# Multi-head cross-attention with residual and layer normalisation over eight batches

A Trainium2 kernel in raw Bass, and a series of changes to it. Each change is traced through the code, then its result is given.

Each engine has its own block, and counted semaphores order them. The tensor engine first folds the query and key weights of eight heads into `A` (`fold_A`) and, within the first four steps, the value and output weights into `C` (`fold_C`); the scalar engine takes the high part of each product from PSUM and the vector engine the remainder. There are thirty-two steps, one per batch and head pair: scores, softmax, context and output products run as a pipeline in which `LAG` and `OUT_LAG` separate the stages. The middle batches run in a `Fori` on each engine, with unrolled steps before and after. Loads and stores go mainly through the sync queue, with the first `wq_raw` tiles on the scalar queue.

## The inputs

The reference program's inputs, by name, type and shape:

~~~text
x: float32 [8, 256, 256]
ctx_768: float32 [8, 256, 192]
mask_BxS2_if1: int32 [8, 256]
L0_xattn_Wq: float32 [256, 2048]
L0_xattn_Wk: float32 [192, 2048]
L0_xattn_Wv: float32 [192, 2048]
L0_xattn_Wo: float32 [2048, 256]
L0_xattn_gamma: float32 [256]
L0_xattn_beta: float32 [256]
~~~

## The kernel

This version passes the check below. Parts that the changes do not touch are left out, as marked.

~~~python
from contextlib import ExitStack
import numpy as np
import concourse.bass as bass
from concourse import mybir
F32 = mybir.dt.float32
F32R = mybir.dt.float32r
I32 = mybir.dt.int32
ALU = mybir.AluOpType
ACT = mybir.ActivationFunctionType
P = 128
B = 8
S = 256
KV = 256
H = 8
D = 256
DI = 256
DL = 192
EPS = 1e-5
SCALE = 1.0 / D ** 0.5
UP = DL - P
PAIRS = H // 2
STEPS = B * PAIRS
QT = S // P
KT = KV // P
IT = DI // P
DT = D // P
PW = 2 * P + 2 * UP
MASKED = -3.0e38
WARMING = 4
LAG = 3
OUT_LAG = LAG + 1
SQ = 32
SQUARES = KV // SQ
ROWS = P // SQ
APART = 16
def attention_kernel(nc, xT, x, ctxT, ctx, mask, wqT, wkT, wvT, wo, gamma, beta, out, scratch):
    es = ExitStack()
    with es:
        def sb(name, shape, dt=F32):
            return es.enter_context(nc.sbuf_tensor(name, shape, dt))
        def bank(name, shape):
            return es.enter_context(nc.psum_tensor(name, shape, F32))
        def sem(name):
            return es.enter_context(nc.semaphore(name))
        wq_raw = sb("wq_raw", [P, H * DT, DI])
        wk_raw = sb("wk_raw", [P, H * DT, DL])
        wv_raw = sb("wv_raw", [P, H * DT, DL])
        wo_raw = sb("wo_raw", [P, H * DT, DI])
        A_hi = sb("A_hi", [P, IT, PAIRS * PW], F32R)
        A_lo = sb("A_lo", [P, IT, PAIRS * PW], F32R)
        ctxL_hi = sb("ctxL_hi", [P, KT, P], F32R)
        ctxL_lo = sb("ctxL_lo", [P, KT, P], F32R)
# ... lines 53 to 57 left out
        eps_col = sb("eps_col", [P, QT])
        power_col = sb("power_col", [P, QT])
        gL_hi = sb("gL_hi", [P, 2, S + APART], F32R)[:, :, 0:S]
        gL_lo = sb("gL_lo", [P, 2, S + APART], F32R)[:, :, 0:S]
        gU = sb("gU", [P, 2, S + APART], F32R)[:, :, 0:S]
        xT_hi = sb("xT_hi", [P, IT, S], F32R)
        xT_lo = sb("xT_lo", [P, IT, S], F32R)
        ctxT_hi = sb("ctxT_hi", [P, 2, KV], F32R)
        ctxT_lo = sb("ctxT_lo", [P, 2, KV], F32R)
        CL_hi = sb("CL_hi", [P, H, DI], F32R)
        CL_lo = sb("CL_lo", [P, H, DI], F32R)
        CU_hi = sb("CU_hi", [P, PAIRS, DI], F32R)
        CU_lo = sb("CU_lo", [P, PAIRS, DI], F32R)
        pT_hi = [sb(f"pT_hi{n}", [P, KT, 2, S], F32R) for n in range(2)]
        pT_lo = [sb(f"pT_lo{n}", [P, KT, 2, S], F32R) for n in range(2)]
        gamma_sb = sb("gamma_sb", [P, DI])
        beta_sb = sb("beta_sb", [P, DI])
        ident = sb("ident", [P, P])
        zeros = sb("zeros", [P, DI])
        xT_raw = sb("xT_raw", [P, IT, S])
        ctxT_raw = sb("ctxT_raw", [P, 2, KV])
        ctx_raw = sb("ctx_raw", [P, KT, DL])
        mask_raw = sb("mask_raw", [P, KV], I32)
        mask_low = sb("mask_low", [P, KV])
        mask_bias = sb("mask_bias", [P, KV])
        x_res = sb("x_res", [P, QT, DI])
        neg_scores = sb("neg_scores", [P, 2 * QT, KV])
        probs = [sb(f"probs{n}", [P, 2 * QT, KV]) for n in range(2)]
        squares = sb("squares", [P, SQUARES, 2 * QT, SQ])
        pT_raw = [sb(f"pT_raw{n}", [P, KT, ROWS, 2 * QT, SQ]) for n in range(2)]
        tU_moved = sb("tU_moved", [P, S])
        tU = sb("tU", [P, S])
        y = sb("y", [P, QT, DI])
        y_scaled = sb("y_scaled", [P, QT, DI])
        y_out = sb("y_out", [P, QT, DI])
        y_last = neg_scores[:, 0:QT, :]
        stats = sb("stats", [P, QT, 6])
# ... lines 95 to 99 left out
        rstd = sb("rstd", [P, QT])
        score_bank = [bank("score_bank0", [P, QT, KV]), bank("score_bank1", [P, QT, KV])]
        tL_bank = bank("tL_bank", [P, 2, S])
        tU_bank = bank("tU_bank", [P, 2, S])
        gL_bank = bank("gL_bank", [P, 2, S])
        gU_bank = bank("gU_bank", [P, 2, S])
        out_bank = bank("out_bank", [P, QT, DI])
        spare_bank = bank("spare_bank", [P, 2, S])
        fold_banks = [spare_bank, out_bank, tL_bank, tU_bank]
        def fold_C_banks(j):
            n = (0, 1, 1, 0)[j]
            return fold_banks[2 * n], fold_banks[2 * n + 1]
        pT_banks = [gL_bank, gU_bank]
        def places(name, t):
            if not (isinstance(t, int) and t == STEPS - 2):
                return {"tL": (tL_bank, tL_hi[:], tL_lo[:]),
                        "tU": (tU_bank, tU_hi[:], tU_lo[:])}[name]
            return {"tL": (score_bank[0], xT_hi[:], xT_lo[:]),
                    "tU": (score_bank[1], gU[:, 0, :], gU[:, 1, :])}[name]
        def output(t, q):
            if q == 0 and isinstance(t, int) and t >= STEPS - PAIRS:
                return spare_bank[:].rearrange("p a c -> p (a c)")[:, 0:DI]
            return out_bank[:, q, :]
        q_head_in = [sem(f"q_head_in{h}") for h in range(2)]
        q_weights_in = {j: sem(f"q_weights_in{j}") for j in range(1, PAIRS)}
        o_weights_in = [sem(f"o_weights_in{j}") for j in range(PAIRS)]
        affine_in = sem("affine_in")
        xT_in = sem("xT_in")
        ctxT_in = sem("ctxT_in")
        ctx_in = sem("ctx_in")
        mask_in = sem("mask_in")
        x_res_in = sem("x_res_in")
        out_stored = sem("out_stored")
        constants = sem("constants")
        zeros_made = sem("zeros_made")
        A_product = sem("A_product")
        A_hi_done = sem("A_hi_done")
        A_split = sem("A_split")
        C_product = sem("C_product")
        C_hi_done = sem("C_hi_done")
        C_split = sem("C_split")
        xT_hi_done = sem("xT_hi_done")
# ... lines 142 to 177 left out
        def batch_of(src, b):
            if isinstance(b, int):
                return src[b]
            return src[bass.ds(b, 1)].rearrange("o p a c -> p (o a) c")
        @block.sync
        def _(sp):
            def load_xT(b):
                sp.dma_start(xT_raw[:], batch_of(xT, b)).then_inc(xT_in, 16)
            def load_ctxT(b):
                sp.dma_start(ctxT_raw[:], batch_of(ctxT, b)).then_inc(ctxT_in, 16)
            def load_ctx(b):
                sp.dma_start(ctx_raw[:], batch_of(ctx, b)).then_inc(ctx_in, 16)
            def load_x_res(b):
                sp.dma_start(x_res[:], batch_of(x, b)).then_inc(x_res_in, 16)
            def load_mask(b):
                src = mask[b:b + 1] if isinstance(b, int) else mask[bass.ds(b, 1)]
                sp.dma_start(mask_raw[:], src.broadcast_to((P, KV))).then_inc(mask_in, 16)
            def store_out(b):
                sp.wait_ge(y_out_done, QT * b + QT)
                sp.dma_start(batch_of(out, b), y_out[:]).then_inc(out_stored, 16)
            sp.sem_inc(out_stored, 16)
            for j in range(PAIRS):
                if j > 0:
                    tiles = slice(2 * j * DT, 2 * (j + 1) * DT)
                    sp.dma_start(wk_raw[:, tiles], wkT[:, tiles]).then_inc(q_weights_in[j], 16)
                    sp.dma_start(wq_raw[:, tiles], wqT[:, tiles]).then_inc(q_weights_in[j], 16)
                else:
                    for h in range(2):
                        tiles = slice(h * DT, (h + 1) * DT)
                        sp.dma_start(wk_raw[:, tiles], wkT[:, tiles]).then_inc(q_head_in[h], 16)
                    load_xT(0)
            load_ctxT(0)
            load_mask(0)
            load_ctx(0)
            for j in range(PAIRS):
                tiles = slice(2 * j * DT, 2 * (j + 1) * DT)
                sp.dma_start(wv_raw[:, tiles], wvT[:, tiles]).then_inc(o_weights_in[j], 16)
                sp.dma_start(wo_raw[:, tiles], wo[:, tiles]).then_inc(o_weights_in[j], 16)
            load_x_res(0)
            sp.dma_start(gamma_sb[:], gamma.broadcast_to((P, DI))).then_inc(affine_in, 16)
            sp.dma_start(beta_sb[:], beta.broadcast_to((P, DI))).then_inc(affine_in, 16)
            def load_ahead(b):
                sp.wait_ge(xT_split, b)
                load_xT(b)
                sp.wait_ge(ctxT_split, b)
                load_ctxT(b)
                sp.wait_ge(mask_lowered, b)
                load_mask(b)
            def load_ctx_ahead(b):
                sp.wait_ge(ctx_split, 2 * b)
                load_ctx(b)
            def load_residual(b):
                sp.wait_ge(out_bank_read, b + 1)
                load_x_res(b)
            def carry_squares(t, j, raw_free=True):
                sp.wait_ge(squares_done, 2 * t + 2)
                sp.dma_start(scratch[j].rearrange("i c k jj r -> (i c) (k jj r)"),
                             squares[:].rearrange("p s n r -> p (s n r)")).then_inc(squares_stored, 16)
                sp.wait_ge(squares_stored, 16 * t + 16)
                if raw_free:
                    sp.wait_ge(pT_split, 2 * (t - 2) + 2)
                for jj in range(ROWS):
                    sp.dma_start(pT_raw[j % 2][SQ * jj:SQ * (jj + 1)].rearrange("c k i n r -> c k i (n r)"),
                                 scratch[j][:, :, :, jj, :].rearrange("i c k r -> c k i r")).then_inc(pT_in[j % 2], 16)
# ... lines 242 to 247 left out
            carry_squares(4, 0)
            with sp.Fori(1, B - 1) as b:
                load_ahead(b + 1)
                carry_squares(PAIRS * b + 1, 1)
# ... lines 252 to 254 left out
                load_residual(b)
                carry_squares(PAIRS * b + 4, 0)
                store_out(b - 1)
            carry_squares(STEPS - 3, 1)
            load_residual(B - 1)
            store_out(B - 2)
            for q in range(QT):
                sp.wait_ge(y_out_done, QT * (B - 1) + 1 + q)
                sp.dma_start(out[B - 1][:, q, :], y_last[:, q, :]).then_inc(out_stored, 16)
            sp.wait_ge(out_stored, 16 * (B + QT))
        @block.tensor
        def _(pe):
            def split_products(into, pairs, first=True, last=True, shared=False):
                for n, (stationary, moving) in enumerate(pairs):
                    ins = nc.tensor.matmul(into, stationary, moving, start=first and n == 0,
                                           stop=last and n == len(pairs) - 1, skip_group_check=shared)
                return ins
            def fold_A(h):
                if h < 2:
                    pe.wait_ge(q_head_in[h], 32)
                elif h % 2 == 0:
                    pe.wait_ge(q_weights_in[h // 2], 32)
                if h >= len(fold_banks):
                    pe.wait_ge(A_split, 2 * (h - len(fold_banks)) + 2)
                dst = fold_banks[h % len(fold_banks)][:].rearrange("p a c -> p (a c)")
                for i in range(IT):
                    for d in range(DT):
                        ins = nc.tensor.matmul(dst[:, i * DL:(i + 1) * DL],
                                               wq_raw[:, h * DT + d, i * P:(i + 1) * P],
                                               wk_raw[:, h * DT + d, :], start=d == 0, stop=d == DT - 1)
                ins.then_inc(A_product, 1)
            def fold_C(j):
                pe.wait_ge(o_weights_in[j], 32)
                if j == 0:
                    pe.wait_ge(A_split, 2 * H)
                if j >= 2:
                    pe.wait_ge(C_split, 2 * (PAIRS - 1 - j) + 2)
                lower, upper = fold_C_banks(j)
                for hh in range(2):
                    h = 2 * j + hh
                    for d in range(DT):
                        ins = nc.tensor.matmul(lower[:, hh, :], wv_raw[:, h * DT + d, 0:P],
                                               wo_raw[:, h * DT + d, :], start=d == 0, stop=d == DT - 1)
                ins.then_inc(C_product, 1)
                for hh in range(2):
                    h = 2 * j + hh
                    for d in range(DT):
                        ins = nc.tensor.matmul(upper[hh * UP:(hh + 1) * UP, 0, :],
                                               wv_raw[:, h * DT + d, P:DL],
                                               wo_raw[:, h * DT + d, :], start=d == 0, stop=d == DT - 1)
                ins.then_inc(C_product, 1)
            def query_products(t, j, b):
                if j == 0:
                    pe.wait_ge(xT_split, b + 1)
                col = j * PW
                def tile(into, at):
                    pairs = []
                    for i in range(IT):
                        hi, lo = A_hi[:, i, at:at + P], A_lo[:, i, at:at + P]
                        pairs += [(hi, xT_hi[:, i, :]), (hi, xT_lo[:, i, :]), (lo, xT_hi[:, i, :])]
                    return split_products(into, pairs)
# ... lines 316 to 318 left out
            def scores(t, j, b, heads=(0, 1)):
                if j == 0:
                    pe.wait_ge(ctxT_split, b + 1)
                for hh in heads:
                    if hh == 0:
                        pe.wait_ge(g_hi_done, 3 * t + 3)
                        pe.wait_ge(g_split, 3 * t + 2)
                    for q in range(QT):
                        rows = slice(q * P, (q + 1) * P)
# ... lines 328 to 331 left out
                        if hh == 0 and q == 0:
                            pe.wait_ge(g_split, 3 * t + 3)
                        ins = split_products(score_bank[hh][:, q, :], [(lo, ctxT_hi[:, 0, :])], first=False)
                    ins.then_inc(scores_done, 1)
            def transposes(t):
                for hh in range(2):
                    pe.wait_ge(probs_done, 2 * t + 1 + hh)
                    if t == STEPS - 1:
                        pe.wait_ge(pT_split, 2 * t - 1 + hh)
                    for k in range(KT):
                        for q in range(QT):
                            ins = nc.tensor.transpose(pT_banks[hh][:, k, q * P:(q + 1) * P],
                                                      probs[t % 2][:, hh * QT + q, k * P:(k + 1) * P],
                                                      ident[:])
                    ins.then_inc(pT_done, 1)
            def context_products(t, j, b):
                if j == 0:
                    pe.wait_ge(C_split, 2 * (PAIRS - 1))
                    pe.wait_ge(ctx_split, 2 * b + 2)
                hi, lo, tL, tU = pT_hi[j % 2], pT_lo[j % 2], places("tL", t)[0], places("tU", t)[0]
                def halves(into, stationary, moving, first=False, last=False):
                    for hh in range(2):
                        ins = split_products(into[:, hh, :], [(stationary, moving[:, hh, :])],
                                             first=first and hh == 0, last=last, shared=True)
                    return ins
                pe.wait_ge(pT_hi_done, 2 * t + 2)
                if isinstance(t, int) and t == STEPS - 1:
                    for k in range(KT):
                        halves(tU, ctxU[:, k, :], hi[:, k], first=k == 0)
                    pe.wait_ge(pT_split, 2 * t + 2)
                    for k in range(KT):
                        upper = halves(tU, ctxU[:, k, :], lo[:, k], last=k == KT - 1)
                    upper.then_inc(t_product, 1)
                    for k in range(KT):
                        halves(tL, ctxL_hi[:, k, :], hi[:, k], first=k == 0)
                        halves(tL, ctxL_lo[:, k, :], hi[:, k])
                        lower = halves(tL, ctxL_hi[:, k, :], lo[:, k], last=k == KT - 1)
                    lower.then_inc(t_product, 1)
                    return
                for k in range(KT):
                    halves(tL, ctxL_hi[:, k, :], hi[:, k], first=k == 0)
                    halves(tL, ctxL_lo[:, k, :], hi[:, k])
                if isinstance(t, int) and STEPS - 4 <= t < STEPS - 2:
                    pe.wait_ge(tU_summed, 2 * t)
                for k in range(KT):
                    halves(tU, ctxU[:, k, :], hi[:, k], first=k == 0)
                by_squares = not (isinstance(t, int) and t >= STEPS - 2)
                for k in range(KT):
                    pe.wait_ge(pT_split, 2 * t + (k + 1 if by_squares else 2))
                    end = k == KT - 1
                    lower = halves(tL, ctxL_hi[:, k, :], lo[:, k], last=end)
                    if end:
                        lower.then_inc(t_product, 1)
                    upper = halves(tU, ctxU[:, k, :], lo[:, k], last=end)
                upper.then_inc(t_product, 1)
            def output_lower(t, j, b, q):
                _, L_hi, L_lo = places("tL", t)
                own = isinstance(t, int) and t >= STEPS - PAIRS
                if j == 0 and q == (1 if own else 0):
                    pe.wait_ge(out_bank_read, b + 1)
                if j == 0:
                    pe.wait_ge(C_split, 2 * PAIRS)
                pe.wait_ge(t_split, 2 * t + 1)
                rows = slice(q * P, (q + 1) * P)
                pairs = []
# ... lines 397 to 400 left out
            def output_upper(t, j, q):
                _, U_hi, U_lo = places("tU", t)
                pe.wait_ge(t_split, 2 * t + 2)
                rows = slice(q * P, (q + 1) * P)
                hi, lo = U_hi[:, rows], U_lo[:, rows]
                pairs = [(hi, CU_hi[:, j]), (hi, CU_lo[:, j]), (lo, CU_hi[:, j])]
                return split_products(output(t, q), pairs, first=False, last=j == PAIRS - 1, shared=True)
            def output_lowers(t, j, b):
                for q in range(QT):
                    output_lower(t, j, b, q)
            def output_uppers(t, j):
                for q in range(QT):
                    ins = output_upper(t, j, q)
                ins.then_inc(out_product, 1)
            def output_products(t, j, b):
                output_lowers(t, j, b)
                output_uppers(t, j)
            def step(t, j, b, folds=()):
                jb, bb = (j - LAG) % PAIRS, b - 1 if j < LAG else b
                ja, ba = (j + 1) % PAIRS, b + 1 if j == PAIRS - 1 else b
                scores(t, j, b)
                query_products(t + 1, ja, ba)
                if not (isinstance(t, int) and t < OUT_LAG):
                    output_products(t - OUT_LAG, j, b - 1)
                for pair in folds:
                    fold_C(pair)
                if not (isinstance(t, int) and t < LAG):
                    context_products(t - LAG, jb, bb)
            pe.wait_ge(zeros_made, 1)
            for _ in range(WARMING):
                nc.tensor.matmul(score_bank[0][:, 0, :], zeros[:, 0:P], zeros[:], start=True, stop=True)
            for h in range(H - 2):
                fold_A(h)
            pe.wait_ge(A_split, 4)
            query_products(0, 0, 0)
            for h in range(H - 2, H):
                fold_A(h)
            for t in range(PAIRS):
                step(t, t, 0, folds=[t])
            for t in range(PAIRS, PAIRS + 2):
                step(t, t % PAIRS, t // PAIRS)
            with pe.Fori(1, B - 1) as b:
                step(PAIRS * b + 2, 2, b)
                step(PAIRS * b + 3, 3, b)
                step(PAIRS * b + 4, 0, b + 1)
                step(PAIRS * b + 5, 1, b + 1)
            step(STEPS - 2, 2, B - 1)
            scores(STEPS - 1, 3, B - 1)
            output_lowers(STEPS - 5, 3, B - 2)
            context_products(STEPS - 4, 0, B - 1)
            output_uppers(STEPS - 5, 3)
            pe.wait_ge(constants, 3)
            transposes(STEPS - 2)
            output_lowers(STEPS - 4, 0, B - 1)
# ... lines 455 to 466 left out
        def _(act):
            def hi_part(dst, src):
                return nc.scalar.activation(dst, src, ACT.Copy)
            def A_hi_part(h):
                act.wait_ge(A_product, h + 1)
                src = fold_banks[h % len(fold_banks)][:].rearrange("p a c -> p (a c)")[:, 0:IT * DL] \
                    .rearrange("p (i f) -> p i f", i=IT)
                low = (h // 2) * PW + (h % 2) * P
                up = (h // 2) * PW + 2 * P + (h % 2) * UP
                hi_part(A_hi[:, :, low:low + P], src[:, :, 0:P]).then_inc(A_hi_done, 1)
                hi_part(A_hi[:, :, up:up + UP], src[:, :, P:DL]).then_inc(A_hi_done, 1)
            def C_hi_part(j):
                lower, upper = fold_C_banks(j)
                act.wait_ge(C_product, 2 * j + 1)
                hi_part(CL_hi[:, 2 * j:2 * j + 2, :], lower[:]).then_inc(C_hi_done, 1)
                act.wait_ge(C_product, 2 * j + 2)
                hi_part(CU_hi[:, j, :], upper[:, 0, :]).then_inc(C_hi_done, 1)
            def ctxT_hi_part(b):
                act.wait_ge(ctxT_in, 16 * b + 16)
                hi_part(ctxT_hi[:], ctxT_raw[:]).then_inc(ctxT_hi_done, 1)
            def gU_hi_part(t):
                act.wait_ge(g_product, 2 * t + 1)
                hi_part(gU[0:UP, 0, :], gU_bank[0:UP, 0, :]).then_inc(g_hi_done, 1)
                hi_part(gU[UP:P, 1, :], gU_bank[UP:P, 0, :]).then_inc(g_hi_done, 1)
            def gL_hi_part(t):
                act.wait_ge(g_product, 2 * t + 2)
                hi_part(gL_hi[:], gL_bank[:]).then_inc(g_hi_done, 1)
            def exponentials(t, j, heads=(0, 1)):
                if not (isinstance(t, int) and t < 2):
                    act.wait_ge(squares_done, 2 * (t - 1))
                for n in [QT * hh + q for hh in heads for q in range(QT)]:
                    act.wait_ge(max_done, 4 * t + 1 + n)
                    nc.scalar.activation(probs[j % 2][:, n, :], neg_scores[:, n, :], ACT.Exp,
                                         bias=neg_max[:, n:n + 1], scale=-1.0,
                                         accum_out=row_sum[:, n:n + 1]).then_inc(exp_done, 1)
            def xT_hi_part(b):
                act.wait_ge(xT_in, 16 * b + 16)
                hi_part(xT_hi[:], xT_raw[:]).then_inc(xT_hi_done, 1)
            def pT_hi_part(t, j):
                if isinstance(t, int) and t >= STEPS - 2:
                    for hh in range(2):
                        act.wait_ge(pT_done, 2 * (t - STEPS + 2) + 1 + hh)
                        hi_part(pT_hi[j % 2][:, :, hh, :], pT_banks[hh][:]).then_inc(pT_hi_done, 1)
                    return
                act.wait_ge(pT_in[j % 2], 16 * ROWS // 2 * (t - j % 2) + 16 * ROWS)
                for k in range(KT):
                    hi_part(pT_hi[j % 2][:, k].rearrange("p hh (q i r) -> p (hh q) i r", q=QT, i=ROWS),
                            pT_raw[j % 2][:, k].rearrange("p i n r -> p n i r")).then_inc(pT_hi_done, 1)
            def ctx_hi_part(b):
                act.wait_ge(ctx_in, 16 * b + 16)
                lower, upper = ctx_raw[:, :, 0:P], ctx_raw[:, :, P:DL]
                hi_part(ctxL_hi[:], lower).then_inc(ctx_hi_done, 1)
                hi_part(ctxU[:, :, 0:UP], upper).then_inc(ctx_hi_done, 1)
            def tL_hi_part(t, nth=1):
                act.wait_ge(t_product, 2 * t + nth)
                L_bank, L_hi, _ = places("tL", t)
                hi_part(L_hi, L_bank[:]).then_inc(t_hi_done, 1)
            def tU_move(t, nth=2):
                act.wait_ge(t_product, 2 * t + nth)
                U_bank = places("tU", t)[0]
                nc.scalar.activation(tU_moved[0:UP, :], U_bank[UP:P, 0, :], ACT.Copy).then_inc(tU_share_moved, 1)
                nc.scalar.activation(tU_moved[UP:P, :], U_bank[0:UP, 1, :], ACT.Copy).then_inc(tU_share_moved, 1)
            def t_hi_part(t):
                tL_hi_part(t)
                tU_move(t)
            def tU_hi_part(t):
                act.wait_ge(tU_summed, 2 * t + 2)
                if isinstance(t, int) and STEPS - 4 <= t < STEPS - 2:
                    act.wait_ge(out_product, t)
                hi_part(places("tU", t)[1], tU[:]).then_inc(t_hi_done, 1)
            def step(t, j, b, folds=()):
# ... lines 538 to 540 left out
                if j == PAIRS - 1 and not (isinstance(t, int) and t < PAIRS):
                    ctx_hi_part(b)
                exponentials(t, j, heads=[0])
                if before:
                    tU_hi_part(t - OUT_LAG)
                exponentials(t, j, heads=[1])
                if j == PAIRS - 1:
                    ctxT_hi_part(b + 1)
                gU_hi_part(t + 1)
                gL_hi_part(t + 1)
                if j == 2 and not (isinstance(b, int) and b == B - 1):
                    xT_hi_part(b + 1)
                if isinstance(t, int) and t == 1:
                    ctx_hi_part(b)
                if not (isinstance(t, int) and t < LAG - 1):
                    pT_hi_part(t - LAG + 1, (j - LAG + 1) % PAIRS)
                for pair in folds:
                    C_hi_part(pair)
            for h in range(2):
                tiles = slice(h * DT, (h + 1) * DT)
                act.dma_start(wq_raw[:, tiles], wqT[:, tiles]).then_inc(q_head_in[h], 16)
            A_hi_part(0)
            A_hi_part(1)
            xT_hi_part(0)
            for h in range(2, H - 2):
                A_hi_part(h)
            gU_hi_part(0)
            gL_hi_part(0)
            ctxT_hi_part(0)
            for h in range(H - 2, H):
                A_hi_part(h)
            for t in range(PAIRS):
                step(t, t, 0, folds=[t])
            for t in range(PAIRS, PAIRS + 2):
                step(t, t % PAIRS, t // PAIRS)
            with act.Fori(1, B - 1) as b:
                step(PAIRS * b + 2, 2, b)
                step(PAIRS * b + 3, 3, b)
                step(PAIRS * b + 4, 0, b + 1)
# ... lines 580 to 599 left out
        def _(dve):
            def waited():
                dve.sem_inc(waits_passed, 1)
            def lo_part(dst, whole, hi):
                return nc.vector.tensor_tensor(dst, whole, hi.bitcast(F32), ALU.subtract)
            def A_lo_part(h):
                src = fold_banks[h % len(fold_banks)][:].rearrange("p a c -> p (a c)")[:, 0:IT * DL] \
                    .rearrange("p (i f) -> p i f", i=IT)
                low = (h // 2) * PW + (h % 2) * P
                up = (h // 2) * PW + 2 * P + (h % 2) * UP
                dve.wait_ge(A_hi_done, 2 * h + 2)
                lo_part(A_lo[:, :, low:low + P], src[:, :, 0:P], A_hi[:, :, low:low + P]).then_inc(A_split, 1)
                lo_part(A_lo[:, :, up:up + UP], src[:, :, P:DL], A_hi[:, :, up:up + UP]).then_inc(A_split, 1)
            def C_lo_part(j):
                lower, upper = fold_C_banks(j)
                dve.wait_ge(C_hi_done, 2 * j + 1)
                lo_part(CL_lo[:, 2 * j:2 * j + 2, :], lower[:], CL_hi[:, 2 * j:2 * j + 2, :]).then_inc(C_split, 1)
                dve.wait_ge(C_hi_done, 2 * j + 2)
                lo_part(CU_lo[:, j, :], upper[:, 0, :], CU_hi[:, j, :]).then_inc(C_split, 1)
            def lower_mask(b):
                dve.wait_ge(mask_in, 16 * b + 16)
                nc.vector.tensor_scalar(mask_low[:], mask_raw[:], 0, MASKED, ALU.is_equal,
                                        ALU.mult).then_inc(mask_lowered, 1)
            def finish_mask(b):
                dve.wait_ge(mask_lowered, b + 1)
                nc.vector.tensor_scalar(mask_bias[:], mask_low[:], 4.0, None, ALU.mult).then_inc(mask_ready, 1)
            def gU_lo_part(t, hh):
                dve.wait_ge(g_hi_done, 3 * t + 1 + hh)
                own, other = (slice(0, UP), slice(UP, P))[::1 if hh == 0 else -1]
                lo_part(gU[other, hh, :], gU_bank[own, 0, :], gU[own, hh, :]).then_inc(g_split, 1)
            def gL_lo_part(t):
                dve.wait_ge(g_hi_done, 3 * t + 3)
                lo_part(gL_lo[:], gL_bank[:], gL_hi[:]).then_inc(g_split, 1)
# ... lines 633 to 643 left out
            def inverse_sum(t, hh):
                if isinstance(t, int) and t == STEPS - 1:
                    dve.wait_ge(probs_done, 2 * t - 1 + hh)
                dve.wait_ge(exp_done, 4 * t + QT * (hh + 1))
                nc.vector.reciprocal(inv_sum[:, QT * hh:QT * hh + QT],
                                     row_sum[:, QT * hh:QT * hh + QT]).then_inc(inv_done, 1)
            def transpose_squares(t, j, hh):
                if hh == 0 and not (isinstance(t, int) and t == 0):
                    dve.wait_ge(squares_stored, 16 * t)
                dve.wait_ge(probs_done, 2 * t + 1 + hh)
                rows = slice(QT * hh, QT * hh + QT)
                nc.vector.transpose(squares[:, :, rows, :].rearrange("p s n c -> p n s c"),
                                    probs[j % 2][:, rows, :].rearrange("p n (s c) -> p n s c", c=SQ)) \
                    .then_inc(squares_done, 1)
            def pT_lo_part(t):
                if t == STEPS - 2:
                    dve.wait_ge(pT_split, 2 * t)
                for hh in range(2):
                    dve.wait_ge(pT_hi_done, 2 * t + 1 + hh)
                    lo_part(pT_lo[t % 2][:, :, hh, :], pT_banks[hh][:], pT_hi[t % 2][:, :, hh, :]).then_inc(pT_split, 1)
            def t_lo_part_lower(t):
                dve.wait_ge(t_hi_done, 2 * t + 1)
                L_bank, L_hi, L_lo = places("tL", t)
                lo_part(L_lo, L_bank[:], L_hi).then_inc(t_split, 1)
            def tU_sum(t):
                if isinstance(t, int) and t >= STEPS - 4:
                    dve.wait_ge(t_split, 2 * t)
                dve.wait_ge(tU_share_moved, 2 * t + 2)
                for hh, part in enumerate((slice(0, UP), slice(UP, P))):
                    nc.vector.tensor_tensor(tU[part, :], places("tU", t)[0][part, hh, :], tU_moved[part, :],
                                            ALU.add).then_inc(tU_summed, 1)
            def t_lo_part_upper(t):
                dve.wait_ge(t_hi_done, 2 * t + 2)
                _, U_hi, U_lo = places("tU", t)
                lo_part(U_lo, tU[:], U_hi).then_inc(t_split, 1)
            def add_residual(b):
                dve.wait_ge(x_res_in, 16 * b + 16)
                dve.wait_ge(out_product, PAIRS * b + PAIRS)
                nc.vector.tensor_tensor(y[:], out_bank[:], x_res[:], ALU.add).then_inc(out_bank_read, 1)
            def statistics(b):
                dve.wait_ge(out_bank_read, b + 2)
                for q in range(QT):
                    nc.vector.bn_stats(stats[:, q, :], y[:, q, :]).then_inc(stats_done, 1)
                for q in range(QT):
                    dve.wait_ge(stats_done, QT * b + q + 1)
                    waited()
                    nc.vector.bn_aggr(mean_var[:, q, :], stats[:, q, :]).then_inc(mean_done, 1)
            def centre_tile(q):
                nc.vector.scalar_tensor_tensor(
                    y_scaled[:, q, :], y[:, q, :], mean_var[:, q, 0:1], gamma_sb[:],
                    ALU.subtract, ALU.mult).then_inc(y_scaled_done, 1)
            def normalise_tile(b, q, into):
                dve.wait_ge(y_scaled_done, QT * b + q + 1)
                nc.vector.scalar_tensor_tensor(
                    into[:, q, :], y_scaled[:, q, :], rstd[:, q:q + 1], beta_sb[:],
                    ALU.mult, ALU.add).then_inc(y_out_done, 1)
            def centre(b):
                for q in range(QT):
                    if q == 0:
                        dve.wait_ge(mean_done, QT * b + QT)
                    centre_tile(q)
            def normalise(b):
                dve.wait_ge(rstd_done, b + 1)
                dve.wait_ge(out_stored, 16 * b + 16)
                for q in range(QT):
                    normalise_tile(b, q, y_out)
# ... lines 710 to 724 left out
                if j == 3:
                    finish_mask(b + 1)
                if by_squares:
                    transpose_squares(t, j, 0)
                if ends is not None and j == 0:
                    centre(ends)
                gU_lo_part(t + 1, 0)
                gU_lo_part(t + 1, 1)
                gL_lo_part(t + 1)
                if by_squares:
                    transpose_squares(t, j, 1)
                if ends is not None and j == 0:
                    normalise(ends)
                if ends is not None and j == 3:
                    add_residual(ends)
                    statistics(ends)
                for pair in folds:
                    C_lo_part(pair)
            dve.sem_inc(out_bank_read, 1)
            for h in range(H - 2):
                A_lo_part(h)
            gU_lo_part(0, 0)
            gU_lo_part(0, 1)
            gL_lo_part(0)
            for h in range(H - 2, H):
                A_lo_part(h)
            lower_mask(0)
            finish_mask(0)
            for t in range(PAIRS):
                step(t, t, 0, folds=[t])
            dve.wait_ge(affine_in, 32)
            for t in range(PAIRS, PAIRS + 2):
                step(t, t % PAIRS, t // PAIRS)
            with dve.Fori(1, B - 1) as b:
                step(PAIRS * b + 2, 2, b)
                step(PAIRS * b + 3, 3, b, ends=b - 1)
                step(PAIRS * b + 4, 0, b + 1, ends=b - 1)
# ... lines 762 to 787 left out
            normalise(B - 2)
            for q in range(QT):
                dve.wait_ge(out_product, STEPS + q)
                if q == 0:
                    dve.wait_ge(x_res_in, 16 * B)
                nc.vector.tensor_tensor(y[:, q, :], output(STEPS - 1, q), x_res[:, q, :], ALU.add) \
                    .then_inc(out_bank_read, 1)
                dve.wait_ge(out_bank_read, B + 1 + q)
                nc.vector.bn_stats(stats[:, q, :], y[:, q, :]).then_inc(stats_done, 1)
                dve.wait_ge(stats_done, QT * (B - 1) + 1 + q)
                nc.vector.bn_aggr(mean_var[:, q, :], stats[:, q, :]).then_inc(mean_done, 1)
                dve.wait_ge(mean_done, QT * (B - 1) + 1 + q)
                centre_tile(q)
            for q in range(QT):
                dve.wait_ge(rstd_done, B + q)
                normalise_tile(B - 1, q, y_last)
        @block.gpsimd
        def _(pool):
            nc.gpsimd.memset(zeros[:], 0.0).then_inc(zeros_made, 1)
            nc.gpsimd.memset(ident[:], 0.0).then_inc(constants, 1)
            nc.gpsimd.memset(eps_col[:], EPS)
            nc.gpsimd.memset(power_col[:], -0.5).then_inc(constants, 1)
            pool.wait_ge(constants, 2)
            nc.gpsimd.affine_select(out=ident[:], in_=ident[:], compare_op=ALU.not_equal, fill=1.0, base=0,
                                    pattern=[[-1, P]], channel_multiplier=1).then_inc(constants, 1)
            def normalise_probs(t, j, heads=(0, 1)):
                for hh in heads:
                    rows = slice(QT * hh, QT * hh + QT)
                    inv = inv_sum[:, rows].rearrange("p (n o) -> p n o", o=1).broadcast_to((P, QT, KV))
                    pool.wait_ge(inv_done, 2 * t + 1 + hh)
                    nc.gpsimd.tensor_tensor(probs[j % 2][:, rows, :], probs[j % 2][:, rows, :], inv, ALU.mult) \
                        .then_inc(probs_done, 1)
            def deviation(b):
                pool.wait_ge(mean_done, QT * b + QT)
                nc.gpsimd.tensor_tensor(var_eps[:], mean_var[:, :, 1], eps_col[:], ALU.add).then_inc(var_eps_done, 1)
                pool.wait_ge(var_eps_done, b + 1)
                nc.gpsimd.tensor_tensor(rstd[:], var_eps[:], power_col[:], ALU.pow).then_inc(rstd_done, 1)
            def lo_part(dst, whole, hi):
                return nc.gpsimd.tensor_tensor(dst, whole, hi.bitcast(F32), ALU.subtract)
            def xT_lo_part(b):
                pool.wait_ge(xT_hi_done, b + 1)
                lo_part(xT_lo[:], xT_raw[:], xT_hi[:]).then_inc(xT_split, 1)
            def pT_lo_part(t, j):
                for k in range(KT):
                    pool.wait_ge(pT_hi_done, 2 * t + 1 + k)
                    nc.gpsimd.tensor_tensor(
                        pT_lo[j % 2][:, k].rearrange("p hh (q i r) -> p (hh q) i r", q=QT, i=ROWS),
                        pT_raw[j % 2][:, k].rearrange("p i n r -> p n i r"),
                        pT_hi[j % 2][:, k].rearrange("p hh (q i r) -> p (hh q) i r", q=QT, i=ROWS).bitcast(F32),
                        ALU.subtract).then_inc(pT_split, 1)
            def ctx_lo_part(b):
                pool.wait_ge(ctx_hi_done, 2 * b + 2)
                lower, upper = ctx_raw[:, :, 0:P], ctx_raw[:, :, P:DL]
                lo_part(ctxL_lo[:], lower, ctxL_hi[:]).then_inc(ctx_split, 1)
                lo_part(ctxU[:, :, UP:2 * UP], upper, ctxU[:, :, 0:UP]).then_inc(ctx_split, 1)
            def ctxT_lo_part(b):
                pool.wait_ge(ctxT_hi_done, b + 1)
                lo_part(ctxT_lo[:], ctxT_raw[:], ctxT_hi[:]).then_inc(ctxT_split, 1)
# ... lines 846 to 882 left out
def kernel(x, ctx_768, mask_BxS2_if1, L0_xattn_Wq, L0_xattn_Wk, L0_xattn_Wv, L0_xattn_Wo, L0_xattn_gamma,
           L0_xattn_beta):
    import concourse.bacc as bacc
    from concourse.bass_utils import run_bass_kernel_spmd
    def tiles(a):
        *lead, rows, cols = a.shape
        return np.ascontiguousarray(np.moveaxis(a.reshape(*lead, rows // P, P, cols), -3, -2))
# ... lines 890 to 907 left out
    args = [nc.dram_tensor(name, a.shape, mybir.dt.from_np(a.dtype), kind="ExternalInput").ap()
            for name, a in inputs.items()]
    out = nc.dram_tensor("out", (B, P, QT, DI), F32, kind="ExternalOutput").ap()
    scratch = nc.dram_tensor("scratch", (PAIRS, ROWS, SQ, KT, ROWS, 2 * QT * SQ), F32, kind="Internal").ap()
# ... lines 912 to 916 left out
~~~

## The check

Each version is built for the chip and then run in the instruction-level simulator with its race detector on. The run must end, and the outputs must be finite and agree with the reference within bounds. A version can fail by a data race (a PSUM bank conflict among them), a semaphore race, a deadlock, NaN or inf, wrong values, a read of memory that it has not written, or a refusal by the build. The simulator fills memory that was never written with NaN and refuses most reads of bytes that still belong to an earlier tile.

## Change 1, to the kernel above

~~~diff
--- before.py
+++ after.py
@@ -26,7 +26,7 @@
 DT = D // P
 PW = 2 * P + 2 * UP
 MASKED = -3.0e38
-WARMING = 4
+WARMING = 7
 LAG = 3
 OUT_LAG = LAG + 1
 SQ = 32
@@ -73,7 +73,7 @@
         gamma_sb = sb("gamma_sb", [P, DI])
         beta_sb = sb("beta_sb", [P, DI])
         ident = sb("ident", [P, P])
-        zeros = sb("zeros", [P, DI])
+        zeros = sb("zeros", [P, P])
         xT_raw = sb("xT_raw", [P, IT, S])
         ctxT_raw = sb("ctxT_raw", [P, 2, KV])
         ctx_raw = sb("ctx_raw", [P, KT, DL])
@@ -196,15 +196,14 @@
                 sp.wait_ge(y_out_done, QT * b + QT)
                 sp.dma_start(batch_of(out, b), y_out[:]).then_inc(out_stored, 16)
             sp.sem_inc(out_stored, 16)
-            for j in range(PAIRS):
-                if j > 0:
-                    tiles = slice(2 * j * DT, 2 * (j + 1) * DT)
-                    sp.dma_start(wk_raw[:, tiles], wkT[:, tiles]).then_inc(q_weights_in[j], 16)
-                    sp.dma_start(wq_raw[:, tiles], wqT[:, tiles]).then_inc(q_weights_in[j], 16)
-                else:
-                    for h in range(2):
-                        tiles = slice(h * DT, (h + 1) * DT)
-                        sp.dma_start(wk_raw[:, tiles], wkT[:, tiles]).then_inc(q_head_in[h], 16)
+            for d in range(DT):
+                sp.dma_start(wk_raw[:, d:d + 1], wkT[:, d:d + 1]).then_inc(q_head_in[0], 16)
+            sp.dma_start(wk_raw[:, DT:2 * DT], wkT[:, DT:2 * DT]).then_inc(q_head_in[1], 16)
+            for j in range(1, PAIRS):
+                tiles = slice(2 * j * DT, 2 * (j + 1) * DT)
+                sp.dma_start(wk_raw[:, tiles], wkT[:, tiles]).then_inc(q_weights_in[j], 16)
+                sp.dma_start(wq_raw[:, tiles], wqT[:, tiles]).then_inc(q_weights_in[j], 16)
+                if j == 1:
                     load_xT(0)
             load_ctxT(0)
             load_mask(0)
@@ -270,18 +269,21 @@
                                            stop=last and n == len(pairs) - 1, skip_group_check=shared)
                 return ins
             def fold_A(h):
-                if h < 2:
-                    pe.wait_ge(q_head_in[h], 32)
-                elif h % 2 == 0:
+                if h == 1:
+                    pe.wait_ge(q_head_in[1], 32)
+                elif h > 0 and h % 2 == 0:
                     pe.wait_ge(q_weights_in[h // 2], 32)
                 if h >= len(fold_banks):
                     pe.wait_ge(A_split, 2 * (h - len(fold_banks)) + 2)
                 dst = fold_banks[h % len(fold_banks)][:].rearrange("p a c -> p (a c)")
-                for i in range(IT):
-                    for d in range(DT):
+                for d in range(DT):
+                    if h == 0:
+                        pe.wait_ge(q_head_in[0], 32 * d + 32)
+                    for i in range(IT):
                         ins = nc.tensor.matmul(dst[:, i * DL:(i + 1) * DL],
                                                wq_raw[:, h * DT + d, i * P:(i + 1) * P],
-                                               wk_raw[:, h * DT + d, :], start=d == 0, stop=d == DT - 1)
+                                               wk_raw[:, h * DT + d, :], start=d == 0 and i == 0, stop=d == DT - 1,
+                                               skip_group_check=True)
                 ins.then_inc(A_product, 1)
             def fold_C(j):
                 pe.wait_ge(o_weights_in[j], 32)
@@ -428,7 +430,7 @@
                     context_products(t - LAG, jb, bb)
             pe.wait_ge(zeros_made, 1)
             for _ in range(WARMING):
-                nc.tensor.matmul(score_bank[0][:, 0, :], zeros[:, 0:P], zeros[:], start=True, stop=True)
+                nc.tensor.matmul(score_bank[0][:, 0, 0:P], zeros[:], zeros[:], start=True, stop=True)
             for h in range(H - 2):
                 fold_A(h)
             pe.wait_ge(A_split, 4)
@@ -556,9 +558,9 @@
                     pT_hi_part(t - LAG + 1, (j - LAG + 1) % PAIRS)
                 for pair in folds:
                     C_hi_part(pair)
-            for h in range(2):
-                tiles = slice(h * DT, (h + 1) * DT)
-                act.dma_start(wq_raw[:, tiles], wqT[:, tiles]).then_inc(q_head_in[h], 16)
+            for d in range(DT):
+                act.dma_start(wq_raw[:, d:d + 1], wqT[:, d:d + 1]).then_inc(q_head_in[0], 16)
+            act.dma_start(wq_raw[:, DT:2 * DT], wqT[:, DT:2 * DT]).then_inc(q_head_in[1], 16)
             A_hi_part(0)
             A_hi_part(1)
             xT_hi_part(0)
@@ -740,6 +742,7 @@
                     statistics(ends)
                 for pair in folds:
                     C_lo_part(pair)
+            nc.vector.memset(zeros[:], 0.0).then_inc(zeros_made, 1)
             dve.sem_inc(out_bank_read, 1)
             for h in range(H - 2):
                 A_lo_part(h)
@@ -803,7 +806,6 @@
                 normalise_tile(B - 1, q, y_last)
         @block.gpsimd
         def _(pool):
-            nc.gpsimd.memset(zeros[:], 0.0).then_inc(zeros_made, 1)
             nc.gpsimd.memset(ident[:], 0.0).then_inc(constants, 1)
             nc.gpsimd.memset(eps_col[:], EPS)
             nc.gpsimd.memset(power_col[:], -0.5).then_inc(constants, 1)
~~~

The change splits head 0's `wq_raw` and `wk_raw` loads by `d`, reorders `fold_A` with one `start` per bank, shrinks `zeros`, clears it on the vector engine and lengthens the warm-up. Two things are to be checked: whether `q_head_in[0]` reaching `32 * d + 32` means that both tiles of that `d` have landed, and whether the `i == 1` columns begin from cleared written-bits in `fold_A`.

`q_head_in` still has two entries. Entry 0 now takes 16 from each of four loads: `wk_raw[:, d:d + 1]` on the sync queue and `wq_raw[:, d:d + 1]` on the scalar queue, each for `d` of 0 and 1. No wait separates the loads on either queue, so all four can be in flight together. Before `d == 0`, `pe.wait_ge(q_head_in[0], 32 * d + 32)` asks for 32 of the final 64. The two tiles of `d == 0` supply 32, but so do the two `wq_raw` tiles alone. The Trainium skill, in "DMA: Bandwidth & Descriptors", says that completion is not FIFO per issuing engine and that loads sharing a semaphore fill each other's count. A count of 32 therefore does not show that `wk_raw` tile 0 has landed.

The `start` matmul writes columns 0 to 191 and clears the written-bits of the whole 512-column bank. The `i == 1` matmul at `d == 0` writes columns 192 to 383 and overwrites, so that place holds. The first wait on `q_head_in[0]` is a semaphore race.

Verdict: it fails with a semaphore race.

Result: the version failed with a semaphore race.

~~~text
SemaphoreRace: PE (I-284) waits for semaphore $100 q_head_in0 >= 32, which can be met by Activation (I-1529) (incremented it to 16), SP (I-53) (incremented it to 32) and also by Activation (I-1530) (incremented it to 48), SP (I-54) (incremented it to 64): on hardware the wait may pass after either.
~~~

## Change 2, to the kernel above

~~~diff
--- before.py
+++ after.py
@@ -277,11 +277,14 @@
                 if h >= len(fold_banks):
                     pe.wait_ge(A_split, 2 * (h - len(fold_banks)) + 2)
                 dst = fold_banks[h % len(fold_banks)][:].rearrange("p a c -> p (a c)")
-                for i in range(IT):
-                    for d in range(DT):
+                for d in range(DT):
+                    if h == 0:
+                        pe.wait_ge(q_head_in[0], 32 * d + 32)
+                    for i in range(IT):
                         ins = nc.tensor.matmul(dst[:, i * DL:(i + 1) * DL],
                                                wq_raw[:, h * DT + d, i * P:(i + 1) * P],
-                                               wk_raw[:, h * DT + d, :], start=d == 0, stop=d == DT - 1)
+                                               wk_raw[:, h * DT + d, :], start=d == 0 and i == 0, stop=d == DT - 1,
+                                               skip_group_check=True)
                 ins.then_inc(A_product, 1)
             def fold_C(j):
                 pe.wait_ge(o_weights_in[j], 32)
~~~

The change makes `d` the outer loop of `fold_A`, sets `start` only on the bank's first matmul, and adds a wait on `q_head_in[0]` before each `d` of head 0. Two things are to be checked: whether the `i == 1` columns overwrite rather than accumulate at `d == 0`, and whether the loads that increment `q_head_in[0]` bring it to every value that `fold_A(0)` awaits.

`dst` is one bank of 512 fp32 columns; `i == 0` writes columns 0 to 191 and `i == 1` columns 192 to 383, on all 128 partitions. The Trainium skill, in "PSUM — Partial Sum Buffer", says that a starting matmul clears the bits of the whole bank on the quadrants it writes. The `i == 1` matmul at `d == 0` thus meets clear bits and overwrites, and `d == 1` adds. This place holds.

The loads are unchanged: for head 0 the sync queue adds 16 to `q_head_in[0]` with `wk_raw[:, tiles]`, and the scalar queue adds 16 with `wq_raw[:, tiles]`. Each is issued once, so the count ends at 32. The top wait and the `d == 0` wait pass, but `d == 1` asks `32 * d + 32`, which is 64.

The tensor engine stops before head 0's last two matmuls, and `ins.then_inc(A_product, 1)` rides on the final one. `A_hi_part(0)` waits for `A_product` 1, and `A_lo_part(0)` for `A_hi_done` 2. All three engines stand still, a deadlock.

Verdict: it deadlocks.

Result: the version deadlocked.

~~~text
DeadlockException: Deadlock detected!
simulate(): machine quiescent with 76 timeline(s) still parked — deadlock:
  core 0 I-1529: parked on SemWait { wait: SyncWait { sync_type: semaphore, id: 118, ant_name: Some("A_product"), wait_mode: sem_ge_imm, wait_value: Some(1), wait_reg: None }, receive_overhead_ns: 8 }
  core 0 I-1530: parked on DeviceAcquire { device: Engine { engine: Activation, component: WAIT_STAGE }, role: OTHER, parts: DeviceParts { mask: 65535, mode: 0 } }
  core 0 I-1532: parked on DeviceAcquire { device: Engine { engine: Activation, component: WAIT_STAGE }, role: OTHER, parts: DeviceParts { mask: 65535, mode: 0 } }
  core 0 I-1533: parked on DeviceAcquire { device: Engine { engine: Activation, component: WAIT_STAGE }, role: OTHER, parts: DeviceParts { mask: 65535, mode: 0 } }
[cut]
~~~

## Change 3, to the kernel above

This one passes the check and is taken as given; a later change starts from it.

~~~diff
--- before.py
+++ after.py
@@ -120,7 +120,7 @@
             if q == 0 and isinstance(t, int) and t >= STEPS - PAIRS:
                 return spare_bank[:].rearrange("p a c -> p (a c)")[:, 0:DI]
             return out_bank[:, q, :]
-        q_head_in = [sem(f"q_head_in{h}") for h in range(2)]
+        q_head_in = [sem(f"q_head_in{n}") for n in range(DT + 1)]
         q_weights_in = {j: sem(f"q_weights_in{j}") for j in range(1, PAIRS)}
         o_weights_in = [sem(f"o_weights_in{j}") for j in range(PAIRS)]
         affine_in = sem("affine_in")
~~~

## Change 4, on top of change 3

~~~diff
--- before.py
+++ after.py
@@ -26,7 +26,7 @@
 DT = D // P
 PW = 2 * P + 2 * UP
 MASKED = -3.0e38
-WARMING = 4
+WARMING = 7
 LAG = 3
 OUT_LAG = LAG + 1
 SQ = 32
@@ -73,7 +73,7 @@
         gamma_sb = sb("gamma_sb", [P, DI])
         beta_sb = sb("beta_sb", [P, DI])
         ident = sb("ident", [P, P])
-        zeros = sb("zeros", [P, DI])
+        zeros = sb("zeros", [P, P])
         xT_raw = sb("xT_raw", [P, IT, S])
         ctxT_raw = sb("ctxT_raw", [P, 2, KV])
         ctx_raw = sb("ctx_raw", [P, KT, DL])
@@ -196,15 +196,14 @@
                 sp.wait_ge(y_out_done, QT * b + QT)
                 sp.dma_start(batch_of(out, b), y_out[:]).then_inc(out_stored, 16)
             sp.sem_inc(out_stored, 16)
-            for j in range(PAIRS):
-                if j > 0:
-                    tiles = slice(2 * j * DT, 2 * (j + 1) * DT)
-                    sp.dma_start(wk_raw[:, tiles], wkT[:, tiles]).then_inc(q_weights_in[j], 16)
-                    sp.dma_start(wq_raw[:, tiles], wqT[:, tiles]).then_inc(q_weights_in[j], 16)
-                else:
-                    for h in range(2):
-                        tiles = slice(h * DT, (h + 1) * DT)
-                        sp.dma_start(wk_raw[:, tiles], wkT[:, tiles]).then_inc(q_head_in[h], 16)
+            for d in range(DT):
+                sp.dma_start(wk_raw[:, d:d + 1], wkT[:, d:d + 1]).then_inc(q_head_in[d], 16)
+            sp.dma_start(wk_raw[:, DT:2 * DT], wkT[:, DT:2 * DT]).then_inc(q_head_in[DT], 16)
+            for j in range(1, PAIRS):
+                tiles = slice(2 * j * DT, 2 * (j + 1) * DT)
+                sp.dma_start(wk_raw[:, tiles], wkT[:, tiles]).then_inc(q_weights_in[j], 16)
+                sp.dma_start(wq_raw[:, tiles], wqT[:, tiles]).then_inc(q_weights_in[j], 16)
+                if j == 1:
                     load_xT(0)
             load_ctxT(0)
             load_mask(0)
@@ -270,18 +269,21 @@
                                            stop=last and n == len(pairs) - 1, skip_group_check=shared)
                 return ins
             def fold_A(h):
-                if h < 2:
-                    pe.wait_ge(q_head_in[h], 32)
-                elif h % 2 == 0:
+                if h == 1:
+                    pe.wait_ge(q_head_in[DT], 32)
+                elif h > 0 and h % 2 == 0:
                     pe.wait_ge(q_weights_in[h // 2], 32)
                 if h >= len(fold_banks):
                     pe.wait_ge(A_split, 2 * (h - len(fold_banks)) + 2)
                 dst = fold_banks[h % len(fold_banks)][:].rearrange("p a c -> p (a c)")
-                for i in range(IT):
-                    for d in range(DT):
+                for d in range(DT):
+                    if h == 0:
+                        pe.wait_ge(q_head_in[d], 32)
+                    for i in range(IT):
                         ins = nc.tensor.matmul(dst[:, i * DL:(i + 1) * DL],
                                                wq_raw[:, h * DT + d, i * P:(i + 1) * P],
-                                               wk_raw[:, h * DT + d, :], start=d == 0, stop=d == DT - 1)
+                                               wk_raw[:, h * DT + d, :], start=d == 0 and i == 0, stop=d == DT - 1,
+                                               skip_group_check=True)
                 ins.then_inc(A_product, 1)
             def fold_C(j):
                 pe.wait_ge(o_weights_in[j], 32)
@@ -428,7 +430,7 @@
                     context_products(t - LAG, jb, bb)
             pe.wait_ge(zeros_made, 1)
             for _ in range(WARMING):
-                nc.tensor.matmul(score_bank[0][:, 0, :], zeros[:, 0:P], zeros[:], start=True, stop=True)
+                nc.tensor.matmul(score_bank[0][:, 0, 0:P], zeros[:], zeros[:], start=True, stop=True)
             for h in range(H - 2):
                 fold_A(h)
             pe.wait_ge(A_split, 4)
@@ -556,9 +558,9 @@
                     pT_hi_part(t - LAG + 1, (j - LAG + 1) % PAIRS)
                 for pair in folds:
                     C_hi_part(pair)
-            for h in range(2):
-                tiles = slice(h * DT, (h + 1) * DT)
-                act.dma_start(wq_raw[:, tiles], wqT[:, tiles]).then_inc(q_head_in[h], 16)
+            for d in range(DT):
+                act.dma_start(wq_raw[:, d:d + 1], wqT[:, d:d + 1]).then_inc(q_head_in[0], 16)
+            act.dma_start(wq_raw[:, DT:2 * DT], wqT[:, DT:2 * DT]).then_inc(q_head_in[1], 16)
             A_hi_part(0)
             A_hi_part(1)
             xT_hi_part(0)
@@ -740,6 +742,7 @@
                     statistics(ends)
                 for pair in folds:
                     C_lo_part(pair)
+            nc.vector.memset(zeros[:], 0.0).then_inc(zeros_made, 1)
             dve.sem_inc(out_bank_read, 1)
             for h in range(H - 2):
                 A_lo_part(h)
@@ -803,7 +806,6 @@
                 normalise_tile(B - 1, q, y_last)
         @block.gpsimd
         def _(pool):
-            nc.gpsimd.memset(zeros[:], 0.0).then_inc(zeros_made, 1)
             nc.gpsimd.memset(ident[:], 0.0).then_inc(constants, 1)
             nc.gpsimd.memset(eps_col[:], EPS)
             nc.gpsimd.memset(power_col[:], -0.5).then_inc(constants, 1)
~~~

The change splits head 0's weight loads by `d` over `q_head_in`, reorders `fold_A` with one `start` per bank, shrinks `zeros`, clears it on the vector engine and lengthens the warm-up. Two things are to be checked: whether the `i == 1` columns begin from cleared written-bits, and whether the sync and scalar queues' increments give each `q_head_in` entry the 32 that `fold_A` awaits, from the tiles it reads.

`start=d == 0 and i == 0` falls on the matmul into columns 0 to 191 of a 512-column bank. It clears the written-bits of the whole bank on the four quadrants written, then sets only its own columns. The `i == 1` matmul at `d == 0` writes columns 192 to 383, finds clear bits and overwrites; `d == 1` adds. That place holds.

The sync block spreads its loads: `wk_raw` tile 0 to entry 0, tile 1 to entry 1, head 1 to entry `DT`. The scalar block sends both `wq_raw[:, d:d + 1]` loads to `q_head_in[0]` and head 1's to `q_head_in[1]`. The totals are 48, 32 and 16. Before `d == 0`, `pe.wait_ge(q_head_in[d], 32)` needs 32 of 48, which `wk_raw` tile 0 and `wq_raw` tile 1 supply while `wq_raw` tile 0 is still in flight. Sharing a queue does not order two loads' increments of one semaphore, so this is a semaphore race.

Entry 1's 32 also omits `wq_raw` tile 1, and `fold_A(1)` awaits 32 where 16 arrive. Both waits come later in the tensor engine's program.

Verdict: it fails with a semaphore race.

Result: the version failed with a semaphore race.

~~~text
SemaphoreRace: PE (I-284) waits for semaphore $100 q_head_in0 >= 32, which can be met by Activation (I-1529) (incremented it to 16), SP (I-53) (incremented it to 32) and also by SP (I-53) (incremented it to 32), Activation (I-1530) (incremented it to 48): on hardware the wait may pass after either.
~~~

## Change 5, to the kernel above

~~~diff
--- before.py
+++ after.py
@@ -740,6 +740,7 @@
                     statistics(ends)
                 for pair in folds:
                     C_lo_part(pair)
+            nc.vector.memset(zeros[:], 0.0).then_inc(zeros_made, 1)
             dve.sem_inc(out_bank_read, 1)
             for h in range(H - 2):
                 A_lo_part(h)
@@ -803,7 +804,6 @@
                 normalise_tile(B - 1, q, y_last)
         @block.gpsimd
         def _(pool):
-            nc.gpsimd.memset(zeros[:], 0.0).then_inc(zeros_made, 1)
             nc.gpsimd.memset(ident[:], 0.0).then_inc(constants, 1)
             nc.gpsimd.memset(eps_col[:], EPS)
             nc.gpsimd.memset(power_col[:], -0.5).then_inc(constants, 1)
~~~

The change moves the memset of `zeros`, with its increment of `zeros_made`, from the head of the gpsimd block to the vector block, ahead of its first `sem_inc` on `out_bank_read`. Two things are to be checked: whether the warm-up matmuls read `zeros` only after the vector memset has completed, and whether the gpsimd block's remaining memsets still bring `constants` to the counts that its readers await.

`nc.vector.memset(zeros[:], 0.0).then_inc(zeros_made, 1)` now heads the vector block's instructions; above it stand only function definitions, and it waits for nothing. It writes all 128 by 256 elements. The tensor block begins with `pe.wait_ge(zeros_made, 1)`, and the four warm-up matmuls that read `zeros[:, 0:P]` and `zeros[:]` follow. The Trainium skill, in "PSUM — Partial Sum Buffer", says that an increment attached to an engine instruction fires on its completion. The gpsimd memset is removed, so the one increment is the vector engine's, and a count of 1 means that `zeros` is written. The matmuls are ordered behind it, and no circle exists because the memset needs no other engine.

In the gpsimd block the `ident` memset brings `constants` to 1 and the `power_col` memset to 2. `pool.wait_ge(constants, 2)` then passes, and `affine_select` adds the third. The tensor block's `pe.wait_ge(constants, 3)` before `transposes` finds 3. The removed memset incremented `zeros_made` only, so these counts are complete without it.

Verdict: it passes the check.

Result: the version passed the check.

## Change 6, to the kernel above

~~~diff
--- before.py
+++ after.py
@@ -277,11 +277,14 @@
                 if h >= len(fold_banks):
                     pe.wait_ge(A_split, 2 * (h - len(fold_banks)) + 2)
                 dst = fold_banks[h % len(fold_banks)][:].rearrange("p a c -> p (a c)")
-                for i in range(IT):
-                    for d in range(DT):
+                for d in range(DT):
+                    if h == 0:
+                        pe.wait_ge(q_head_in[d], 32)
+                    for i in range(IT):
                         ins = nc.tensor.matmul(dst[:, i * DL:(i + 1) * DL],
                                                wq_raw[:, h * DT + d, i * P:(i + 1) * P],
-                                               wk_raw[:, h * DT + d, :], start=d == 0, stop=d == DT - 1)
+                                               wk_raw[:, h * DT + d, :], start=d == 0 and i == 0, stop=d == DT - 1,
+                                               skip_group_check=True)
                 ins.then_inc(A_product, 1)
             def fold_C(j):
                 pe.wait_ge(o_weights_in[j], 32)
~~~

The change makes `d` the outer loop of `fold_A`, sets `start` only on the bank's first matmul, and has head 0 wait for 32 on `q_head_in[d]` before each `d`. Two things are to be checked: whether those waits, with the one kept at the top of `fold_A`, are reachable and cover head 0's tiles, and whether the `i == 1` columns begin from cleared written-bits.

The kept line `pe.wait_ge(q_head_in[h], 32)` runs for head 0 before any of its matmuls. Head 0's loads use `tiles = slice(h * DT, (h + 1) * DT)`, that is tiles 0 and 1, and give entry 0 one 16 from `wk_raw` and one 16 from `wq_raw`. A count of 32 therefore means that all four head 0 tiles have landed. Inside the loop, `d == 0` repeats that wait, and `d == 1` awaits 32 on entry 1, which head 1's two loads supply. The sync block issues its `wk_raw` load with no wait in front, and the scalar block issues its `wq_raw` load before `A_hi_part(0)`. Entry 1 thus reaches 32 without any result of the tensor engine: the extra wait is reachable, and the tiles are covered already.

For each head the `d == 0`, `i == 0` matmul clears the written-bits of its whole bank. The `i == 1` matmul writes columns 192 to 383, whose bits are clear, and overwrites; at `d == 1` both halves add. For heads 4 to 7, which reuse banks, the `A_split` wait precedes that clearing. Both sums are right.

Verdict: it passes the check.

Result: the version passed the check.

## Change 7, on top of change 6

~~~diff
--- before.py
+++ after.py
@@ -73,7 +73,7 @@
         gamma_sb = sb("gamma_sb", [P, DI])
         beta_sb = sb("beta_sb", [P, DI])
         ident = sb("ident", [P, P])
-        zeros = sb("zeros", [P, DI])
+        zeros = sb("zeros", [P, P])
         xT_raw = sb("xT_raw", [P, IT, S])
         ctxT_raw = sb("ctxT_raw", [P, 2, KV])
         ctx_raw = sb("ctx_raw", [P, KT, DL])
@@ -120,7 +120,7 @@
             if q == 0 and isinstance(t, int) and t >= STEPS - PAIRS:
                 return spare_bank[:].rearrange("p a c -> p (a c)")[:, 0:DI]
             return out_bank[:, q, :]
-        q_head_in = [sem(f"q_head_in{h}") for h in range(2)]
+        q_head_in = [sem(f"q_head_in{n}") for n in range(DT + 1)]
         q_weights_in = {j: sem(f"q_weights_in{j}") for j in range(1, PAIRS)}
         o_weights_in = [sem(f"o_weights_in{j}") for j in range(PAIRS)]
         affine_in = sem("affine_in")
@@ -196,15 +196,14 @@
                 sp.wait_ge(y_out_done, QT * b + QT)
                 sp.dma_start(batch_of(out, b), y_out[:]).then_inc(out_stored, 16)
             sp.sem_inc(out_stored, 16)
-            for j in range(PAIRS):
-                if j > 0:
-                    tiles = slice(2 * j * DT, 2 * (j + 1) * DT)
-                    sp.dma_start(wk_raw[:, tiles], wkT[:, tiles]).then_inc(q_weights_in[j], 16)
-                    sp.dma_start(wq_raw[:, tiles], wqT[:, tiles]).then_inc(q_weights_in[j], 16)
-                else:
-                    for h in range(2):
-                        tiles = slice(h * DT, (h + 1) * DT)
-                        sp.dma_start(wk_raw[:, tiles], wkT[:, tiles]).then_inc(q_head_in[h], 16)
+            for d in range(DT):
+                sp.dma_start(wk_raw[:, d:d + 1], wkT[:, d:d + 1]).then_inc(q_head_in[d], 16)
+            sp.dma_start(wk_raw[:, DT:2 * DT], wkT[:, DT:2 * DT]).then_inc(q_head_in[DT], 16)
+            for j in range(1, PAIRS):
+                tiles = slice(2 * j * DT, 2 * (j + 1) * DT)
+                sp.dma_start(wk_raw[:, tiles], wkT[:, tiles]).then_inc(q_weights_in[j], 16)
+                sp.dma_start(wq_raw[:, tiles], wqT[:, tiles]).then_inc(q_weights_in[j], 16)
+                if j == 1:
                     load_xT(0)
             load_ctxT(0)
             load_mask(0)
@@ -270,9 +269,9 @@
                                            stop=last and n == len(pairs) - 1, skip_group_check=shared)
                 return ins
             def fold_A(h):
-                if h < 2:
-                    pe.wait_ge(q_head_in[h], 32)
-                elif h % 2 == 0:
+                if h == 1:
+                    pe.wait_ge(q_head_in[DT], 32)
+                elif h > 0 and h % 2 == 0:
                     pe.wait_ge(q_weights_in[h // 2], 32)
                 if h >= len(fold_banks):
                     pe.wait_ge(A_split, 2 * (h - len(fold_banks)) + 2)
@@ -431,7 +430,7 @@
                     context_products(t - LAG, jb, bb)
             pe.wait_ge(zeros_made, 1)
             for _ in range(WARMING):
-                nc.tensor.matmul(score_bank[0][:, 0, :], zeros[:, 0:P], zeros[:], start=True, stop=True)
+                nc.tensor.matmul(score_bank[0][:, 0, 0:P], zeros[:], zeros[:], start=True, stop=True)
             for h in range(H - 2):
                 fold_A(h)
             pe.wait_ge(A_split, 4)
@@ -559,9 +558,9 @@
                     pT_hi_part(t - LAG + 1, (j - LAG + 1) % PAIRS)
                 for pair in folds:
                     C_hi_part(pair)
-            for h in range(2):
-                tiles = slice(h * DT, (h + 1) * DT)
-                act.dma_start(wq_raw[:, tiles], wqT[:, tiles]).then_inc(q_head_in[h], 16)
+            for d in range(DT):
+                act.dma_start(wq_raw[:, d:d + 1], wqT[:, d:d + 1]).then_inc(q_head_in[d], 16)
+            act.dma_start(wq_raw[:, DT:2 * DT], wqT[:, DT:2 * DT]).then_inc(q_head_in[DT], 16)
             A_hi_part(0)
             A_hi_part(1)
             xT_hi_part(0)
@@ -743,6 +742,7 @@
                     statistics(ends)
                 for pair in folds:
                     C_lo_part(pair)
+            nc.vector.memset(zeros[:], 0.0).then_inc(zeros_made, 1)
             dve.sem_inc(out_bank_read, 1)
             for h in range(H - 2):
                 A_lo_part(h)
@@ -806,7 +806,6 @@
                 normalise_tile(B - 1, q, y_last)
         @block.gpsimd
         def _(pool):
-            nc.gpsimd.memset(zeros[:], 0.0).then_inc(zeros_made, 1)
             nc.gpsimd.memset(ident[:], 0.0).then_inc(constants, 1)
             nc.gpsimd.memset(eps_col[:], EPS)
             nc.gpsimd.memset(power_col[:], -0.5).then_inc(constants, 1)
~~~

The change loads head 0's weights by `d` with a semaphore each and head 1's under `q_head_in[DT]`, shrinks `zeros`, and clears it on the vector engine. Two things are to be checked: whether 32 on each `q_head_in` entry comes from exactly the `wk_raw` and `wq_raw` tiles that `fold_A` then reads, and whether the warm-up matmuls read only `zeros` bytes that the vector memset has written.

`q_head_in` has `DT + 1`, or three, entries. On the sync queue `wk_raw` tile 0 adds 16 to entry 0, tile 1 to entry 1, and `wk_raw[:, DT:2 * DT]` to entry 2. The scalar queue adds 16 to the same three entries with the matching `wq_raw` tiles. Each entry ends at 32 and reaches it only when both of its loads have landed. `fold_A(0)` awaits `q_head_in[d]` before it reads tile `h * DT + d`, which is 0 and then 1. `fold_A(1)` awaits `q_head_in[DT]` and reads tiles 2 and 3, the slice `DT:2 * DT`. The condition `h > 0 and h % 2 == 0` keeps head 0 away from `q_weights_in`, whose keys are 1 to 3. Every tile that heads 0 and 1 read is covered by its wait.

`zeros` is now 128 by 128, and the vector memset of `zeros[:]` writes all of it, with the sole increment of `zeros_made` on that instruction. `pe.wait_ge(zeros_made, 1)` precedes the four warm-up matmuls. Both operands are `zeros[:]`, and the 128 output columns match `score_bank[0][:, 0, 0:P]`, so only written bytes are read.

Verdict: it passes the check.

Result: the version passed the check.
